# Selective-scan layer, recurrent context attention, and routed expert feed-forward

A Trainium2 kernel in raw Bass, and a series of changes to it. Each change is traced through the code, then its result is given.

The kernel runs three stages in turn: a selective-scan layer over groups of four batches, a three-iteration recurrent attention over a context, and a feed-forward stage with routed experts. In the middle stage, 16 groups of four batches give 48 units; each compute engine runs its own loop over n and works on some of the units n + 1 to n - 3, while finished groups go through normalisation, routing and ranking at offsets given by `post`. The Pool engine scatters each token's row into `xs`, sorted by expert, and the expert stage then reads tiles of 256 rows through six buffers. PSUM tensors such as `ps_d`, `ps_rs` and `ps_u` serve several purposes in one iteration, and only counted semaphores order their writers and readers across engines.

## The inputs

The reference program's inputs, by name, type and shape:

~~~text
x: float32 [64, 128, 128]
ctx_1024: float32 [64, 77, 128]
L0_attn_W_in: float32 [128, 512]
L0_attn_conv_w: float32 [256, 4]
L0_attn_conv_b: float32 [256]
L0_attn_W_x: float32 [256, 96]
L0_attn_W_dt: float32 [64, 256]
L0_attn_b_dt: float32 [256]
L0_attn_A_log: float32 [256, 16]
L0_attn_D: float32 [256]
L0_attn_W_out: float32 [256, 128]
L0_xattn_Wq: float32 [128, 128]
L0_xattn_Wk: float32 [128, 128]
L0_xattn_Wv: float32 [128, 128]
L0_xattn_gru_wih: float32 [384, 128]
L0_xattn_gru_whh: float32 [384, 128]
L0_xattn_gru_bih: float32 [384]
L0_xattn_gru_bhh: float32 [384]
L0_xattn_slot_norm_w: float32 [128]
L0_xattn_input_norm_w: float32 [128]
L0_ffn_Wr: float32 [128, 8]
L0_ffn_br: float32 [8]
L0_ffn_W1: float32 [8, 128, 512]
L0_ffn_W2: float32 [8, 512, 128]
~~~

## The kernel

This version passes the check below. Parts that the changes do not touch are left out, as marked.

~~~python
from contextlib import ExitStack
import concourse.bass as bass
from concourse import mybir
ALU = mybir.AluOpType
ACT = mybir.ActivationFunctionType
F32 = mybir.dt.float32
BF16 = mybir.dt.bfloat16
I32 = mybir.dt.int32
AX_X = mybir.AxisListType.X
P = 128
GB = 4
T = GB * P
HUGE = 1.0e30
LN_EPS = 1e-5
RMS_EPS = 1e-6
ROWS = 256
XROW = P + 2
SPARE = 2048
NOWHERE = 1.0e6
def after(count_per_group, k, g):
    return g * count_per_group + (k + 1)
def need(eng, sem, value):
    if isinstance(value, int) and value <= 0:
        return
    eng.wait_ge(sem, value)
def hold(eng, sem, value, passed):
    eng.wait_ge(sem, value)
    eng.sem_inc(passed, 1)
def places(nc, stage):
    def sb(name, shape, dt=F32):
        return stage.enter_context(nc.sbuf_tensor(name, shape, dt))
    def psum(name, shape, dt=F32):
        return stage.enter_context(nc.psum_tensor(name, shape, dt))
    def sem(name):
        return stage.enter_context(nc.semaphore(name))
    return sb, psum, sem
def build_program(nc, t, out):
    x, ctx_in = t["x"], t["ctx_1024"]
    B, L, D = x.shape
    DI = t["L0_attn_D"].shape[0]
    NS = t["L0_attn_A_log"].shape[1]
    R = t["L0_attn_W_dt"].shape[0]
    C = DI // P
    NG = B // GB
    NT = B * L
    assert L == P and D == P and C == 2 and R + 2 * NS == 96 and T == 512 and NG % 2 == 0
    NE = t["L0_ffn_Wr"].shape[1]
    xs = nc.dram_tensor("sorted_x", [NE * NT + SPARE, XROW], F32).ap()
    with ExitStack() as stack:
        ident = stack.enter_context(nc.sbuf_tensor("ident", [P, P], F32))
        base = stack.enter_context(nc.sbuf_tensor("base", [P, NE], F32))
        base_start = stack.enter_context(nc.sbuf_tensor("base_start", [P, NE], F32))
        e_index = stack.enter_context(nc.sbuf_tensor("e_index", [P, NE], F32))
        scattered = [stack.enter_context(nc.semaphore(f"scattered{k}")) for k in range(2)]
        last_dest = [stack.enter_context(nc.semaphore(f"last_dest{k}")) for k in range(2)]
        last_rows = [stack.enter_context(nc.semaphore(f"last_rows{k}")) for k in range(2)]
        row = [stack.enter_context(nc.sbuf_tensor(f"row{k}", [P, GB, XROW], F32)) for k in range(4)]
        dest_f = [stack.enter_context(nc.sbuf_tensor(f"dest_f{k}", [P, GB], F32)) for k in range(4)]
        dest = [stack.enter_context(nc.sbuf_tensor(f"dest{k}", [P, GB], I32)) for k in range(4)]
        pieces = row, dest_f, dest, scattered, last_dest, last_rows
        with ExitStack() as first_two:
            M = ctx_in.shape[1]
            x1T = first_two.enter_context(nc.sbuf_tensor("x1T", [P, NT], F32))
            whhT = first_two.enter_context(nc.sbuf_tensor("whhT", [P, 3 * P], F32))
            kq_rows = nc.dram_tensor("kq_rows", [NG, P, GB * M], F32).ap()
            vw_rows = nc.dram_tensor("vw_rows", [NG, GB * M, 3 * P], F32).ap()
            kq_stored = first_two.enter_context(nc.semaphore("kq_stored"))
            vw_stored = first_two.enter_context(nc.semaphore("vw_stored"))
# ... lines 69 to 75 left out
def mamba_stage(nc, t, sb, psum, sem, x1T, ident, made, NG, NS, C, R):
    KW = t["L0_attn_conv_w"].shape[1]
    XW = R + 2 * NS
    U = NS * C
    POOL_FEEDS = [3, 7, 11, 15]
    DVE_FEEDS = [n for n in range(NS) if n not in POOL_FEEDS]
    RING = 4
    DA_RING = 3
    PAIRS = NS // 2
    SLOTS = 4
    M = t["ctx_1024"].shape[1]
    SCALE = float(P) ** -0.5
# ... lines 88 to 131 left out
    bc_dram = nc.dram_tensor("bc_rows", [2, 2, NS, T], F32).ap()
# ... lines 133 to 169 left out
    NW = 9
    MISC_PRE = ["xT", "xb0", "xb1", "dbl", "dt0", "dt1"]
    UNITS = ["P", "K", "V0", "V1", "V2"]
    UNIT_ROWS = [min(P, GB * M - k * P) for k in range(3)]
    PE_UNIT = {5: "P", 9: "K", 13: "V0", 14: "V1", 15: "V2"}
    ACT_UNIT = {6: "P", 10: "K", 14: "V0", 15: "V1"}
    BANK = {"P": 0, "K": 1, "V0": 0, "V1": 0, "V2": 0, "xT": 1, "z0": 1, "xb0": 0, "xb1": 1, "z1": 0, "dbl": 1, "dt0": 0, "dt1": 1, "out": 0, "var": 1}
    ACT_PRE = ["xT", "xb0", "xb1", "dbl", "relu0", "abs0", "relu1", "abs1", "exp", "ln"]
    ACT_TAIL = ["cent", "sq", "lnv", "rstd"]
    POOL_PRE = ["dt", "dtx", "first"]
    PE_SLOT = {0: ["xT"], 1: ["xb0"], 2: ["xb1"], 5: ["dbl"], 7: ["dt0", "dt1"]}
    ACT_SLOT = {1: ["xT"], 4: ["xb0", "xb1"], 6: ["dbl"], 8: ["relu0", "abs0", "relu1", "abs1"], 9: ["exp", "ln"]}
    POOL_SLOT = {10: ["dt"], 11: ["dtx", "first"]}
    def misc(name, g):
        return after(len(MISC_PRE), MISC_PRE.index(name), g)
    def apre(name, g):
        return after(len(ACT_PRE), ACT_PRE.index(name), g)
    def atail(name, g):
        return after(len(ACT_TAIL), ACT_TAIL.index(name), g)
# ... lines 189 to 391 left out
        def root(g):
            act.wait_ge(act_tail, atail("lnv", g))
            act.activation(ps_misc[BANK["var"]][:], lnv[:], ACT.Exp, scale=-0.5).then_inc(act_tail, 1)
# ... lines 395 to 469 left out
    def _(dve):
        dve.wait_ge(w_loaded, 16 * NW)
        dve.wait_ge(consts_pool, 4)
        for k in range(KW):
            dve.tensor_tensor(w_conv[:, k], w_in[:, 0:C * P], conv_row[:, :, k], ALU.mult).then_inc(w_scaled, 1)
        dve.tensor_scalar_add(centre[:], ident[:], -1.0 / P).then_inc(w_scaled, 1)
        for c in range(C):
            dve.tensor_scalar(d_diag[:, c], ident[:], d_col[:, c:c + 1], None, ALU.mult).then_inc(w_scaled, 1)
        dve.wait_ge(w_scaled, KW + 3)
        dve.tensor_reduce(w_mean[:], w_out[:], AX_X, ALU.add).then_inc(w_scaled, 1)
        dve.wait_ge(w_scaled, KW + 4)
        dve.tensor_scalar_mul(w_mean[:], w_mean[:], 1.0 / P).then_inc(w_scaled, 1)
        dve.wait_ge(w_scaled, KW + 5)
        for c in range(C):
            dve.tensor_scalar(w_out[:, c], w_out[:, c], w_mean[:, c:c + 1], None, ALU.subtract).then_inc(w_scaled, 1)
        def gated(g):
            dve.wait_ge(y_added, after(NS, NS - 1, g))
            need(dve, tail_full, after(2, 0, g - 1))
            dve.wait_ge(z_gated, after(C, C - 1, g))
            dve.tensor_tensor(yz[:], ps_y[:], sz[:], ALU.mult).then_inc(yz_ready, 1)
        def normed(g):
            dve.wait_ge(act_tail, atail("rstd", g))
            dve.tensor_tensor(x_slot(g), cent[:], ps_misc[BANK["var"]][:], ALU.mult).then_inc(x1_ready, 1)
        def feed(g, par, n):
            if n == 0:
                dve.wait_ge(pool_pre, ppre("dtx", g))
            dve.wait_ge(b_copied, fed_count(DVE_FEEDS, g, n))
            need(dve, state_ready, after(U, n * C + C - 1, g) - RING * C)
            dve.tensor_tensor(inp[:, n % RING], dtx[:, par], over_c(ps_b[:]), ALU.mult).then_inc(dve_fed, 1)
        def scan(g, par, n, c):
            u = n * C + c
            dve.wait_ge(da_ready, after(U, u, g))
            if c == 0 and n in POOL_FEEDS:
                dve.wait_ge(pool_fed, fed_count(POOL_FEEDS, g, n))
            if c == 0 and n in DVE_FEEDS:
                dve.wait_ge(dve_fed, fed_count(DVE_FEEDS, g, n))
            if c == 0:
                need(dve, hc_ready, after(NS, n, g) - RING)
            dve.tensor_tensor_scan(state[:, n % RING, c], ps_da[u % DA_RING][:], inp[:, n % RING, c], 0.0, ALU.mult, ALU.add).then_inc(state_ready, 1)
        feed(0, 0, 0)
        def group(g, par, first, last):
            for n in range(NS):
                if n + 1 in DVE_FEEDS:
                    feed(g, par, n + 1)
                elif n == NS - 1 and not last:
                    feed(g + 1, 1 - par, 0)
                scan(g, par, n, 0)
                scan(g, par, n, 1)
                if not first and n == 2:
                    gated(g - 1)
                if not first and n == 15:
                    normed(g - 1)
        over_groups(dve, group)
        gated(NG - 1)
        normed(NG - 1)
# ... lines 525 to 658 left out
ITERS = 3
def slot_stage(nc, t, sb, psum, sem, x1T, ident, made, xs, pieces, base, base_start, e_index, NG):
    M = t["ctx_1024"].shape[1]
    NQ = NG // 2
    SCALE = float(P) ** -0.5
    RING = 8
    row, dest_f, dest, scattered, last_dest, last_rows = pieces
    whhT, kq_rows, vw_rows, kq_stored, vw_stored = made
    NE = t["L0_ffn_Wr"].shape[1]
    CAP = (xs.shape[0] - SPARE) // NE
    PER = CAP // (NQ * P)
# ... lines 670 to 672 left out
    FOUR = 4
    units = [(q * FOUR + k, j) for q in range(NG // FOUR) for j in range(ITERS) for k in range(FOUR)]
    place_of = {unit: n for n, unit in enumerate(units)}
    N = len(units)
    ROUND = FOUR * ITERS
# ... lines 678 to 681 left out
    LAST = N + 9
    END = NG - FOUR
# ... lines 684 to 747 left out
    COUNT_AT = 2 * (P + NE)
    def count_bank(g):
        return ps_u[:, COUNT_AT:] if g < END else ps_r
    MOMENTS = ["stats", "mv"]
    CHOICE = ["top", "less", "cand", "which", "hot", "upto"]
    RANKS = ["based", "base", "chosen", "dest_f"]
    END_LOGITS = ["veps", "scaled", "logits"]
    LOGITS = ["veps", "rstd", "scaled", "logits"]
    LABELS = ["gate", "id", "next_id"]
    MAXIMA = ["s", "mx", "nmx"]
    INVERSE = ["rse", "rser"]
    STATE = ["keep", "mix", "h"]
# ... lines 760 to 813 left out
    def ev(names, name, n):
        return after(len(names), names.index(name), n)
    def live(n):
        return 0 <= n < N
    def post(n, late):
        return ready.get(n - late)
    def h_in(n):
# ... lines 821 to 900 left out
    def _(pool):
# ... lines 902 to 905 left out
        pool.memset(pad_rows[:], 0.0).then_inc(const2, 1)
        pool.iota(e_index[:], pattern=[[1, NE]], base=0, channel_multiplier=0, allow_small_or_imprecise_dtypes=True).then_inc(const2, 1)
        pool.iota(base[:], pattern=[[CAP, NE]], base=0, channel_multiplier=0, allow_small_or_imprecise_dtypes=True).then_inc(const2, 1)
        pool.iota(base_start[:], pattern=[[CAP, NE]], base=0, channel_multiplier=0, allow_small_or_imprecise_dtypes=True).then_inc(const2, 1)
        for k in range(2):
            pool.iota(ids[:, k], pattern=[[P, GB]], base=k * T, channel_multiplier=1, allow_small_or_imprecise_dtypes=True).then_inc(const2, 1)
        pool.memset(not_after[:], 0.0).then_inc(const2, 1)
        for k in range(2):
# ... lines 914 to 917 left out
        pool.memset(pad_rows[:, :, P + 1:P + 2], NOWHERE).then_inc(const2, 1)
        pool.affine_select(out=not_after[:], in_=not_after[:], compare_op=ALU.is_gt, fill=-1.0, base=0,
                           pattern=[[1, P]], channel_multiplier=-1).then_inc(const2, 1)
        pool.wait_ge(const2, 18)
        def root_ctx(g):
            k, turn = g % 2, g // 2
            hold(pool, ctx_sumsq[k], turn * GB + GB, passed2[1])
            if g >= RING:
                hold(pool, weighed, place_of[g - RING, ITERS - 1] + 1, passed2[1])
            pool.tensor_scalar_add(ctx_r[:, g % RING], ctx_ss[:, k], RMS_EPS).then_inc(ctx_root[k], 1)
            hold(pool, ctx_root[k], 2 * turn + 1, passed2[1])
            pool.tensor_tensor(ctx_r[:, g % RING], ctx_r[:, g % RING], m_half[0:M], ALU.pow).then_inc(ctx_root[k], 1)
        def root(n):
            pool.wait_ge(meaned, n + 1)
            pool.tensor_tensor(rs[n % 2][:], ms[n % 2][:], m_half[:], ALU.pow).then_inc(rooted, 1)
        def halve(n):
            wait_h(pool, n)
            need(pool, state_made, ev(STATE, "keep", n - 2))
            pool.tensor_scalar(half[n % 2][:], h_in(n), 0.5, None, ALU.mult).then_inc(halved, 1)
        def residual(g):
            hold(pool, state_made, ev(STATE, "h", place_of[g, ITERS - 1]), passed2[1])
            need(pool, u_full, g - 1)
            pool.tensor_tensor(res2[g % 2][:], h[g % RING][:], x1T[:, g * T:(g + 1) * T], ALU.add).then_inc(summed, 1)
        def over_e(ap):
            return ap.rearrange("p (b o) -> p b o", o=1).broadcast_to([P, GB, NE])
        def logits(g):
            k = g % 2
            hold(pool, moments_made, ev(MOMENTS, "mv", g), passed2[1])
            pool.tensor_scalar_add(rstd2[k][:], mv2[k][:, :, 1], LN_EPS).then_inc(logits_made, 1)
            hold(pool, logits_made, ev(LOGITS, "veps", g), passed2[1])
            need(pool, routed, g - 1)
            pool.tensor_tensor(rstd2[k][:], rstd2[k][:], m_half[:], ALU.pow).then_inc(logits_made, 1)
            hold(pool, logits_made, ev(LOGITS, "rstd", g), passed2[1])
            pool.tensor_tensor(lg[k][:], tok[k][:, :, P:], over_e(rstd2[k][:]), ALU.mult).then_inc(logits_made, 1)
            hold(pool, logits_made, ev(LOGITS, "scaled", g), passed2[1])
            pool.tensor_tensor(lg[k][:], lg[k][:], b_r[:].rearrange("p (o e) -> p o e", o=1).broadcast_to([P, GB, NE]), ALU.add).then_inc(logits_made, 1)
        def end_root(g):
            k = g % 2
            pool.wait_ge(end_logits, ev(END_LOGITS, "veps", g - END))
            pool.tensor_tensor(rstd2[k][:], rstd2[k][:], m_half[:], ALU.pow).then_inc(end_rooted, 1)
        def normed(g):
            k = g % 2
            hold(pool, scattered[k], 16 * GB * (g // 2), passed2[1])
            for b in range(GB):
                ins = pool.tensor_scalar(row[k][:, b, 0:P], tok[k][:, b, 0:P], mv2[k][:, b, 0:1], rstd2[k][:, b:b + 1], ALU.subtract, ALU.mult)
            ins.then_inc(rows_done, 1)
        def labels(g):
            k = g % 2
            hold(pool, choice_made, ev(CHOICE, "top", g), passed2[1])
            pool.tensor_scalar(row[k][:, :, P], top[k][:], 0.5, 0.5, ALU.mult, ALU.add).then_inc(labels_made, 1)
            pool.tensor_copy(row[k][:, :, P + 1], ids[:, k]).then_inc(labels_made, 1)
            hold(pool, labels_made, ev(LABELS, "id", g), passed2[1])
            pool.tensor_scalar_add(ids[:, k], ids[:, k], float(2 * T)).then_inc(labels_made, 1)
        def last_labels(g):
            k, r = g % 2, kept_row(g)
            hold(pool, choice_made, ev(CHOICE, "top", g), passed2[1])
            pool.tensor_scalar(row[r][:, :, P], top[k][:], 0.5, 0.5, ALU.mult, ALU.add).then_inc(last_rows[k], 1)
            pool.tensor_copy(row[r][:, :, P + 1], ids[:, k]).then_inc(last_rows[k], 1)
        def scatter(g):
            k = g % 2
            hold(pool, ranks_made, ev(RANKS, "dest_f", g), passed2[1])
            pool.tensor_copy(dest[k][:], dest_f[k][:]).then_inc(dest_cast, 1)
            hold(pool, padded, (g // 2) * 16 + 16, passed2[1])
            hold(pool, dest_cast, g + 1, passed2[1])
            if g >= END:
                hold(pool, end_rows, g - END + 1, passed2[1])
            for b in range(GB):
                pool.indirect_dma_start(xs, bass.IndirectOffsetOnAxis(ap=dest[k][:, b:b + 1], axis=0), row[k][:, b, :], None).then_inc(scattered[k], 16)
        for n in range(LAST):
            if live(n):
                root(n)
            if n == 0:
                root_ctx(0)
            if live(n - 2):
                halve(n - 2)
            g = post(n, 0)
            if g is not None and g < END:
                residual(g)
            g = post(n, 5)
            if g is not None and g >= END:
                labels(g) if g < NG - 2 else last_labels(g)
            g = post(n, 6)
            if g is not None and g < NG - 2:
                scatter(g)
            g = post(n, 4)
            if g is not None and g < END:
                normed(g)
            g = post(n, 2)
            if g is not None:
                logits(g) if g < END else end_root(g)
            g = post(n, 5)
            if g is not None and g < END:
                labels(g)
            for g in ctx_roots(n):
                root_ctx(g)
        pool.wait_ge(padded, NQ * 16)
    @blk.scalar
    def _(act):
        def sum_ctx(g, batches):
            k, turn = g % 2, g // 2
            act.wait_ge(ctx_loaded[k], 16 * turn + 16)
            need(act, ctx_root[k], 2 * turn)
            for b in batches:
                act.activation(ctx_sq[:, k, b], ctx[:, k, b], ACT.Square, scale=SCALE, accum_out=ctx_ss[:, k, b:b + 1]).then_inc(ctx_sumsq[k], 1)
        def square(n):
            wait_h(act, n)
            need(act, ssq_full, n - 1)
# ... lines 1025 to 1035 left out
        def gate_hn(n):
            act.wait_ge(hn_full, n + 1)
            need(act, reset_done, n)
            act.activation(hnb[:], ps_hn[:], ACT.Identity, bias=bias[:, 2:3], scale=0.5).then_inc(hn_read, 1)
# ... lines 1040 to 1049 left out
        def read_u(g, part):
            act.wait_ge(u_full, g + 1)
            need(act, rows_done, min(g - 1, END))
            need(act, end_rows, g - 1 - END)
            bank = ps_u if part == 0 else ps_rs
            act.copy(tok[g % 2][:, 2 * part:2 * part + 2].rearrange("p b d -> p (b d)"), bank[:, 0:2 * (P + NE)]).then_inc(u_read, 1)
        def route_tanh(g):
            if g < END:
                act.wait_ge(logits_made, ev(LOGITS, "logits", g))
            else:
                act.wait_ge(end_logits, ev(END_LOGITS, "logits", g - END))
            need(act, choice_made, ev(CHOICE, "less", g - 2))
            act.activation(route[g % 2][:], lg[g % 2][:], ACT.Tanh, scale=0.5).then_inc(routed, 1)
# ... lines 1063 to 1066 left out
        for n in range(LAST):
            if live(n - 3):
                gate_new(n - 3)
            if live(n):
                copy_scores(n)
            if live(n - 2):
                gate_hn(n - 2)
                gate_r(n - 2)
            if live(n + 1):
                square(n + 1)
            if live(n):
                exps(n)
            g = post(n, 1)
            if g is not None:
                read_u(g, 0)
                read_u(g, 1)
            if live(n - 2):
                gate_z(n - 2)
            g = post(n, 3)
            if g is not None:
                route_tanh(g)
            for g, batches in ctx_parts(n):
                sum_ctx(g, batches)
    @blk.vector
    def _(dve):
# ... lines 1092 to 1094 left out
        def maxima(n):
            g, j = units[n]
            p = n % 2
            dve.wait_ge(scored, n + 1)
            dve.wait_ge(spread_full, n + 1)
            dve.tensor_tensor(sc[p][:], sc[p][:], ps_rs[0:M], ALU.mult).then_inc(maxima_made, 1)
            hold(dve, maxima_made, ev(MAXIMA, "s", n), passed2[0])
            dve.reduce_max(mx[p][:], sc[p][:].rearrange("m (b s) -> m b s", b=GB), AX_X).then_inc(maxima_made, 1)
            dve.wait_ge(maxima_made, ev(MAXIMA, "mx", n))
            if j == 0:
                hold(dve, ctx_root[g % 2], 2 * (g // 2) + 2, passed2[0])
            dve.scalar_tensor_tensor(nmx[p][:], mx[p][:], -1.0, ctx_r[:, g % RING], ALU.mult, ALU.mult).then_inc(maxima_made, 1)
        def normaliser(n):
# ... lines 1108 to 1112 left out
            dve.tensor_tensor(rser[p][:], rse[p][0:M], ctx_r[:, g % RING], ALU.mult).then_inc(inverse_made, 1)
        def denominators(n):
            dve.wait_ge(den_full, n + 1)
            dve.reciprocal(rdn[n % 2][:], ps_d[:, 0:GB]).then_inc(shared, 1)
# ... lines 1117 to 1124 left out
        def reset(n):
            dve.wait_ge(hn_read, n + 1)
            dve.wait_ge(r_read, n + 1)
            dve.scalar_tensor_tensor(rh[:], tr[:], 1.0, hnb[:], ALU.add, ALU.mult).then_inc(reset_done, 1)
# ... lines 1129 to 1145 left out
        def end_residual(g):
            dve.wait_ge(u_full, g - 1)
            dve.wait_ge(state_made, ev(STATE, "h", place_of[g, ITERS - 1]))
            dve.tensor_tensor(res2[g % 2][:], h[g % RING][:], x1T[:, g * T:(g + 1) * T], ALU.add).then_inc(end_summed, 1)
        def statistics(g):
# ... lines 1151 to 1154 left out
            ins.then_inc(moments_made, 1)
            hold(dve, moments_made, ev(MOMENTS, "stats", g), passed2[0])
            for b in range(GB):
                ins = dve.bn_aggr(mv2[k][:, b], stats2[k][:, b])
# ... lines 1159 to 1163 left out
        def end_veps(g):
            k = g % 2
            hold(dve, moments_made, ev(MOMENTS, "mv", g), passed2[0])
            dve.tensor_scalar_add(rstd2[k][:], mv2[k][:, :, 1], LN_EPS).then_inc(end_logits, 1)
        def end_scaled(g):
            k = g % 2
            dve.wait_ge(end_rooted, g - END + 1)
            need(dve, routed, g - 1)
            dve.tensor_tensor(lg[k][:], tok[k][:, :, P:], over_e(rstd2[k][:]), ALU.mult).then_inc(end_logits, 1)
            hold(dve, end_logits, ev(END_LOGITS, "scaled", g - END), passed2[0])
            dve.tensor_tensor(lg[k][:], lg[k][:], over_b(b_r[:]), ALU.add).then_inc(end_logits, 1)
        def end_norm(g):
# ... lines 1176 to 1178 left out
            for b in range(GB):
                ins = dve.tensor_scalar(row[r][:, b, 0:P], tok[k][:, b, 0:P], mv2[k][:, b, 0:1], rstd2[k][:, b:b + 1], ALU.subtract, ALU.mult)
            ins.then_inc(end_rows, 1)
            if g >= NG - 2:
                dve.wait_ge(end_rows, g - END + 1)
                dve.sem_inc(last_rows[k], 1)
        def highest(g):
# ... lines 1186 to 1188 left out
            dve.reduce_max(top[k][:], route[k][:], AX_X).then_inc(choice_made, 1)
            hold(dve, choice_made, ev(CHOICE, "top", g), passed2[0])
            dve.tensor_tensor(cand[k][:], route[k][:], over_e(top[k][:]), ALU.is_lt).then_inc(choice_made, 1)
            hold(dve, choice_made, ev(CHOICE, "less", g), passed2[0])
            dve.scalar_tensor_tensor(cand[k][:], cand[k][:], float(NE), over_b(e_index[:]), ALU.mult, ALU.add).then_inc(choice_made, 1)
            hold(dve, choice_made, ev(CHOICE, "cand", g), passed2[0])
            dve.tensor_reduce(which[k][:], cand[k][:], AX_X, ALU.min).then_inc(choice_made, 1)
        def chosen_expert(g):
            k = g % 2
            hold(dve, choice_made, ev(CHOICE, "which", g), passed2[0])
            dve.tensor_tensor(hot[k][:].rearrange("p e b -> p b e"), over_b(e_index[:]), over_e(which[k][:]), ALU.is_equal).then_inc(choice_made, 1)
            flat = "p e b -> p (e b)"
            hold(dve, choice_made, ev(CHOICE, "hot", g), passed2[0])
            dve.tensor_tensor_scan(upto[k][:].rearrange(flat), carry[:].rearrange(flat), hot[k][:].rearrange(flat), 0.0, ALU.mult, ALU.add).then_inc(choice_made, 1)
        def ranks(g):
# ... lines 1204 to 1206 left out
            dve.wait_ge(counted, g + 1)
            dve.tensor_tensor(place[k][:], ranked, base[:].rearrange("p (e o) -> p e o", o=1).broadcast_to([P, NE, GB]), ALU.add).then_inc(ranks_made, 1)
            hold(dve, ranks_made, ev(RANKS, "based", g), passed2[0])
            dve.tensor_tensor(base[:], base[:], counts[:, n:n + NE], ALU.add).then_inc(ranks_made, 1)
        def destinations(g):
            k = g % 2
            hold(dve, ranks_made, ev(RANKS, "base", g), passed2[0])
            dve.tensor_tensor(place[k][:], place[k][:], hot[k][:], ALU.mult).then_inc(ranks_made, 1)
            hold(dve, ranks_made, ev(RANKS, "chosen", g), passed2[0])
            if g < NG - 2:
                need(dve, dest_cast, g - 1)
            dve.tensor_reduce(dest_f[kept_row(g)][:], place[k][:].rearrange("p e b -> p b e"), AX_X, ALU.add).then_inc(ranks_made, 1)
            if g >= NG - 2:
                dve.wait_ge(ranks_made, ev(RANKS, "dest_f", g))
                dve.sem_inc(last_dest[k], 1)
        dve.wait_ge(w_in_place, 16 * 4)
        dve.tensor_tensor(bias[:, 0:2], bih[:, 0:2], bhh[:, 0:2], ALU.add).then_inc(prep_v, 1)
        dve.wait_ge(prep_v, 1)
        dve.tensor_scalar_mul(bias[:, 0:2], bias[:, 0:2], 0.5).then_inc(prep_v, 1)
        dve.tensor_scalar_mul(bias[:, 2:3], bhh[:, 2:3], 0.5).then_inc(prep_v, 1)
        dve.tensor_copy(w_rows[:, 0:P], ident[:]).then_inc(prep_v, 1)
        dve.wait_ge(prep_pe, 1)
        dve.scalar_tensor_tensor(w_rows[:, P:], ps_u[:, 0:NE], -1.0 / P, w_r[:], ALU.mult, ALU.add).then_inc(prep_v, 1)
        dve.wait_ge(const2, 18)
        for n in range(LAST):
            if live(n):
                mean_sq(n)
            g = post(n, 2)
            if g is not None and n < N:
                statistics(g)
                if g >= END:
                    end_veps(g)
            if live(n - 3):
                kept(n - 3)
                mixed(n - 3)
                new_h(n - 3)
            g = post(n, 0)
            if g is not None and g >= END:
                end_residual(g)
            if live(n):
                maxima(n)
            if live(n - 1):
                denominators(n - 1)
            if live(n - 2):
                reset(n - 2)
            if live(n - 1):
                weights(n - 1)
            g = post(n, 5)
            if g is not None:
                ranks(g)
                destinations(g)
            g = post(n, 4)
            if g is not None:
                highest(g)
                chosen_expert(g)
            g = post(n, 3)
            if g is not None and g >= END:
                end_scaled(g)
                end_norm(g)
            g = post(n, 2)
            if g is not None and n >= N:
                statistics(g)
                end_veps(g)
            if live(n):
                normaliser(n)
            if live(n - 2):
                new_in(n - 2)
    @blk.tensor
    def _(pe):
        made_u = [0]
        made_counts = [0]
        def make_u(g, n):
            k = g % 2
            need(pe, u_read, 2 * made_u[0])
            need(pe, ranks_made, ev(RANKS, "base", min(made_counts[0], END) - 1))
            pe.wait_ge(maxima_made, ev(MAXIMA, "s", min(n, N - 1)))
            if g < END:
                pe.wait_ge(summed, g + 1)
            else:
                pe.wait_ge(end_summed, g - END + 1)
            for b in range(GB):
                at_col = (b % 2) * (P + NE)
                bank = ps_u if b < 2 else ps_rs
                ins = pe.matmul(bank[:, at_col:at_col + P + NE], res2[k][:, b * P:(b + 1) * P], w_rows[:], start=True, stop=True)
            ins.then_inc(u_full, 1)
            made_u[0] += 1
        def count(g):
            k, n = g % 2, NE * GB
            counts = count_bank(g)
            if g < END:
                need(pe, u_read, 2 * made_u[0])
            else:
                need(pe, r_read, N)
                need(pe, ranks_made, ev(RANKS, "base", g - 1))
            pe.wait_ge(choice_made, ev(CHOICE, "upto", g))
            ranked = counts[:, 0:n]
            pe.matmul(ranked, not_after[:], hot[k][:].rearrange("p e b -> p (e b)"), start=True, stop=False, skip_group_check=True)
            pe.matmul(ranked, ones[:], upto[k][:].rearrange("p e b -> p (e b)"), start=False, stop=True, skip_group_check=True)
            pe.matmul(counts[:, n:n + NE], ones[:], upto[k][:, :, GB - 1], start=True, stop=True).then_inc(counted, 1)
            made_counts[0] += 1
        def ssq(n):
            pe.wait_ge(squared, n + 1)
            need(pe, weighed, n - 1)
            for b in range(GB):
                ins = pe.matmul(ps_d[:, b:b + 1], columns(sq[n % 2], b), mean_one[:], start=True, stop=True)
            ins.then_inc(ssq_full, 1)
        def scores(n):
            g, j = units[n]
            need(pe, scored, n)
            if j == 0:
                pe.wait_ge(kq_loaded[g % RING], 16 * (g // RING) + 16)
            for b in range(GB):
                ins = pe.matmul(ps_s[0:M, b * P:(b + 1) * P], kq[:, g % RING, b * M:(b + 1) * M], columns(h_in(n), b), start=True, stop=True)
            ins.then_inc(scores_full, 1)
        def root_spread(n):
            pe.wait_ge(rooted, n + 1)
            need(pe, maxima_made, ev(MAXIMA, "s", n - 1))
            need(pe, u_read, 2 * made_u[0])
            for b in range(GB):
                ins = pe.transpose(ps_rs[0:M, b * P:(b + 1) * P], rs[n % 2][:, b:b + 1].broadcast_to([P, M]), ident[:])
            ins.then_inc(spread_full, 1)
        def den(n):
            p = n % 2
            pe.wait_ge(inverse_made, ev(INVERSE, "rse", n))
            pe.wait_ge(meaned, min(n + 2, N))
            for b in range(GB):
                ins = pe.matmul(ps_d[:, b:b + 1], columns(ex[p], b), rse[p][:, b:b + 1], start=True, stop=True)
            ins.then_inc(den_full, 1)
        def den_spread(n):
            pe.wait_ge(shared, n + 1)
            for b in range(GB):
                ins = pe.transpose(ps_d[0:M, b * P:(b + 1) * P], rdn[n % 2][:, b:b + 1].broadcast_to([P, M]), ident[:])
            ins.then_inc(share_full, 1)
        def gate_hn(n):
            need(pe, hn_read, n)
            pe.matmul(ps_hn[:], whhT[:, 2 * P:], h_in(n), start=True, stop=True).then_inc(hn_full, 1)
        def gate_h(n, k, bank, read):
            need(pe, read, n)
            pe.matmul(bank[:], whhT[:, k * P:(k + 1) * P], h_in(n), start=True, stop=False, skip_group_check=True)
        def gate_x(n, k, bank, full, adds):
            g, j = units[n]
            if j == 0 and k == 0:
                pe.wait_ge(vw_loaded[g % RING], 16 * (g // RING) + 16)
            pe.wait_ge(weighed, n + 1)
            for b in range(GB):
                ins = pe.matmul(bank[:, b * P:(b + 1) * P], vw[:, g % RING, b, k * P:(k + 1) * P], at[n % 2][:, b * P:(b + 1) * P],
                                start=not adds, stop=not adds or b == GB - 1, skip_group_check=True)
            ins.then_inc(full, 1)
        pe.wait_ge(const2, 2)
        ssq(0)
        scores(0)
        pe.wait_ge(const2, 18)
        pe.wait_ge(w_in_place, 16 * 4)
        pe.matmul(ps_u[:, 0:NE], ones[:], w_r[:], start=True, stop=True).then_inc(prep_pe, 1)
        for n in range(LAST):
            if live(n - 2):
                gate_hn(n - 2)
                gate_h(n - 2, 0, ps_r, r_read)
                gate_x(n - 2, 0, ps_r, r_full, True)
            g = post(n, 5)
            if g is not None:
                count(g)
            if live(n):
                root_spread(n)
            if live(n - 1):
                den(n - 1)
            if live(n - 2):
                gate_h(n - 2, 1, ps_z, z_read)
            if live(n - 1):
                den_spread(n - 1)
            g = post(n, 1)
            if g is not None:
                if g == 0:
                    pe.wait_ge(prep_v, 5)
                make_u(g, n)
            if live(n - 2):
                gate_x(n - 2, 1, ps_z, z_full, True)
                need(pe, pre_done, n - 2)
                gate_x(n - 2, 2, ps_xn, xn_full, False)
            if live(n + 1):
                ssq(n + 1)
                scores(n + 1)
    block.__exit__(None, None, None)
def expert_stage(nc, t, sb, psum, sem, ident, xs, pieces, base, base_start, e_index, out):
    NE = t["L0_ffn_Wr"].shape[1]
    FF = t["L0_ffn_W1"].shape[2]
    FC = FF // P
    B = out.shape[0]
    NQ = B // (2 * GB)
    NT = B * P
    NJ = (NT + NE * (ROWS - 1)) // ROWS
    HALVES = ROWS // P
    NBUF = 6
    PEEL = 9
    row, dest_f, dest, scattered, last_dest, last_rows = pieces
    row, dest_f, dest = row[2:], dest_f[2:], dest[2:]
    assert NBUF % 2 == 0 and (NJ - PEEL) % NBUF == 0 and PEEL % 2 == 1 and PEEL >= NBUF and FC == 4
    w1 = sb("w1", [P, NBUF, FF])
    w2 = sb("w2", [P, NBUF, FC, P])
    xrow = sb("xrow", [P, NBUF, HALVES, XROW])
    xcol = sb("xcol", [P, 2, ROWS])
    act_h = sb("act_h", [P, 2, FC, ROWS])
    total = sb("total", [P, NBUF, HALVES, P])
    target = sb("target", [P, NBUF, HALVES], I32)
    orow = sb("orow", [P, NBUF, HALVES, P])
    stats3 = sb("stats3", [P, NBUF, HALVES, 6])
    mv3 = sb("mv3", [P, NBUF, HALVES, 2])
    veps3 = sb("veps3", [P, NBUF, HALVES])
    rstd3 = sb("rstd3", [P, NBUF, HALVES])
    shift3 = sb("shift3", [P, NBUF, HALVES])
    m_half3 = sb("m_half3", [P, 2, HALVES])
    all_ones = sb("all_ones", [P, NE])
    j_index = sb("j_index", [P, NJ])
    count_f = sb("count_f", [P, NE])
    count_i = sb("count_i", [P, NE], I32)
    tiles = sb("tiles", [P, NE])
    tiles_end = sb("tiles_end", [P, NE])
# ... lines 1424 to 1451 left out
    N_STEPS = 15
    AHEAD = 3
# ... lines 1454 to 1465 left out
    def earlier(buf, turn, back):
        return (buf - back) % NBUF, turn if buf >= back else turn - 1
    def within(j, back):
        return not isinstance(j, int) or back <= j < NJ + back
    def width(j):
        return min(2, NJ - j) if isinstance(j, int) else 2
    @blk.sync
    def _(sp):
        sp.wait_ge(step, N_STEPS)
        def load_rows(j, buf):
            r = sp.value_load(first_row[0:1, bass.ds(j, 1)], min_val=0, max_val=xs.shape[0] - ROWS)
            sp.dma_start(xrow[:, buf], xs[bass.ds(r, ROWS)].rearrange("(s p) d -> p s d", p=P)).then_inc(rows_in[buf], 16)
        def load_weights(j, buf):
            e = sp.value_load(expert[0:1, bass.ds(j, 1)], min_val=0, max_val=NE - 1)
            sp.dma_start(w1[:, buf], t["L0_ffn_W1"][bass.ds(e, 1)].rearrange("e d f -> d (e f)")).then_inc(weights_in[buf], 16)
            sp.dma_start(w2[:, buf], t["L0_ffn_W2"][bass.ds(e, 1)].rearrange("e (c p) d -> p (e c) d", p=P)).then_inc(weights_in[buf], 16)
        def tile(j, buf, turn, half):
            need(sp, summed, j - (NBUF - 1))
            load_rows(j, buf)
            if not isinstance(j, int) or j >= AHEAD:
                load_weights(j, buf)
        for j in range(AHEAD):
            load_weights(j, j)
        for lane in range(2):
            sp.wait_ge(scattered[lane], 16 * GB * NQ)
        over_tiles(sp, tile, 0)
    @blk.gpsimd
    def _(pool):
        pool.memset(m_half3[:], -0.5).then_inc(const3, 1)
        pool.memset(all_ones[:], 1.0).then_inc(const3, 1)
        pool.iota(j_index[:], pattern=[[1, NJ]], base=0, channel_multiplier=0, allow_small_or_imprecise_dtypes=True).then_inc(const3, 1)
        for lane in range(2):
            pool.wait_ge(last_dest[lane], 1)
            pool.tensor_copy(dest[lane][:], dest_f[lane][:]).then_inc(last_dest[lane], 1)
            hold(pool, last_dest[lane], 2, passed3)
            hold(pool, last_rows[lane], 3, passed3)
            for b in range(GB):
                pool.indirect_dma_start(xs, bass.IndirectOffsetOnAxis(ap=dest[lane][:, b:b + 1], axis=0), row[lane][:, b, :], None).then_inc(scattered[lane], 16)
        pool.wait_ge(const3, 3)
        def root(j, buf, pair):
            pool.wait_ge(veps_done, pair + 1)
            w = width(j)
            pool.tensor_tensor(rstd3[:, buf:buf + w], veps3[:, buf:buf + w], m_half3[:, 0:w], ALU.pow).then_inc(rooted3, 1)
        def store(j, buf):
            hold(pool, row_done, j + 1, passed3)
            for s in range(HALVES):
                pool.indirect_dma_start(out_rows, bass.IndirectOffsetOnAxis(ap=target[:, buf, s:s + 1], axis=0), orow[:, buf, s], None,
                                        bounds_check=NT - 1, oob_is_err=False).then_inc(out_stored[buf], 16)
        def tile(j, buf, turn, half):
            if buf % 2 == 0 and within(j, 4):
                root(j - 4, earlier(buf, turn, 4)[0], half - 2)
            if within(j, 6):
                store(j - 6, earlier(buf, turn, 6)[0])
        over_tiles(pool, tile, 6)
        for buf in range(NBUF):
            pool.wait_ge(out_stored[buf], 16 * HALVES * len(range(buf, NJ, NBUF)))
    @blk.scalar
    def _(act):
        def normalised(j, buf, turn, pair):
            if buf % 2 == 0:
                act.wait_ge(shifted, pair + 1)
            need(act, out_stored[buf], turn * (16 * HALVES))
            for s in range(HALVES):
                ins = act.activation(orow[:, buf, s], total[:, buf, s], ACT.Identity, bias=shift3[:, buf, s:s + 1], scale=rstd3[:, buf, s:s + 1])
            ins.then_inc(row_done, 1)
        def tile(j, buf, turn, half):
            par = buf % 2
            if within(j, 0):
                for m in range(2):
                    act.wait_ge(h_full, j * 2 + m + 1)
                    if m == 0:
                        need(act, y_full, j - 1)
                    act.activation(act_h[:, par, 2 * m:2 * m + 2].rearrange("p c r -> p (c r)"), ps_h[par][m][:], ACT.Gelu).then_inc(h_act, 1)
            if within(j, 5):
                last, last_turn = earlier(buf, turn, 5)
                normalised(j - 5, last, last_turn, half - 2)
        over_tiles(act, tile, 5)
# ... lines 1543 to 1613 left out
    def _(pe):
        def transposed(j, buf, turn):
            par = buf % 2
            pe.wait_ge(rows_in[buf], turn * 16 + 16)
            need(pe, xcol_read, j - 1)
            for s in range(HALVES):
                ins = pe.transpose(ps_t[par][:, s * P:(s + 1) * P], xrow[:, buf, s, 0:P], ident[:])
            ins.then_inc(xcol_full, 1)
        def up(j, buf, turn):
            par = buf % 2
            pe.wait_ge(xcol_read, j + 1)
            pe.wait_ge(weights_in[buf], turn * 32 + 32)
            for m in range(2):
                need(pe, h_act, j * 2 - 4 + m + 1)
                for k in range(2):
                    c = 2 * m + k
                    ins = pe.matmul(ps_h[par][m][:, k * ROWS:(k + 1) * ROWS], w1[:, buf, c * P:(c + 1) * P], xcol[:, par], start=True, stop=True)
                ins.then_inc(h_full, 1)
        def down(j, buf):
            par = buf % 2
            pe.wait_ge(h_act, j * 2 + 2)
            need(pe, summed, j - 1)
            for s in range(HALVES):
                for c in range(FC):
                    ins = pe.matmul(ps_yy[par][:, s * P:(s + 1) * P], act_h[:, par, c, s * P:(s + 1) * P], w2[:, buf, c], start=c == 0, stop=c == FC - 1)
            ins.then_inc(y_full, 1)
        def tile(j, buf, turn, half):
            if within(j, 0):
                transposed(j, buf, turn)
            if within(j, 1):
                up(j - 1, *earlier(buf, turn, 1))
            if within(j, 2):
                down(j - 2, earlier(buf, turn, 2)[0])
        over_tiles(pe, tile, 2)
    block.__exit__(None, None, None)
_INS = ['x', 'ctx_1024', 'L0_attn_W_in', 'L0_attn_conv_w', 'L0_attn_conv_b', 'L0_attn_W_x', 'L0_attn_W_dt',
# ... lines 1650 to 1652 left out
def kernel(**inputs):
# ... lines 1654 to 1659 left out
    for name in _INS:
        a = np.ascontiguousarray(inputs[name])
        arrays[f"in_{name}"] = a
        tensors[name] = nc.dram_tensor(f"in_{name}", a.shape, mb.dt.from_np(a.dtype), kind="ExternalInput").ap()
    out = nc.dram_tensor("out_x", OUT_SHAPE, F32, kind="ExternalOutput").ap()
# ... lines 1665 to 1667 left out
OUT_SHAPE = (64, 128, 128)
~~~

## The check

Each version is built for the chip and then run in the instruction-level simulator with its race detector on. The run must end, and the outputs must be finite and agree with the reference within bounds. A version can fail by a data race (a PSUM bank conflict among them), a semaphore race, a deadlock, NaN or inf, wrong values, a read of memory that it has not written, or a refusal by the build. The simulator fills memory that was never written with NaN and refuses most reads of bytes that still belong to an earlier tile.

## Change 1, to the kernel above

~~~diff
--- before.py
+++ after.py
@@ -1372,17 +1372,22 @@
                 den(n - 1)
             if live(n - 2):
                 gate_h(n - 2, 1, ps_z, z_read)
-            if live(n - 1):
-                den_spread(n - 1)
             g = post(n, 1)
             if g is not None:
                 if g == 0:
                     pe.wait_ge(prep_v, 5)
-                make_u(g, n)
+                make_u(g, 0)
+            if live(n - 1):
+                den_spread(n - 1)
             if live(n - 2):
                 gate_x(n - 2, 1, ps_z, z_full, True)
                 need(pe, pre_done, n - 2)
                 gate_x(n - 2, 2, ps_xn, xn_full, False)
+            if g is not None:
+                make_u(g, 1)
+            g = post(n, 4)
+            if g is not None:
+                count(g)
             if live(n + 1):
                 ssq(n + 1)
                 scores(n + 1)
@@ -1399,7 +1404,6 @@
     NBUF = 6
     PEEL = 9
     row, dest_f, dest, scattered, last_dest, last_rows = pieces
-    row, dest_f, dest = row[2:], dest_f[2:], dest[2:]
     assert NBUF % 2 == 0 and (NJ - PEEL) % NBUF == 0 and PEEL % 2 == 1 and PEEL >= NBUF and FC == 4
     w1 = sb("w1", [P, NBUF, FF])
     w2 = sb("w2", [P, NBUF, FC, P])
~~~

This change calls `make_u` twice per group around `den_spread` and `gate_x`, adds a `count` at `post(n, 4)`, and lets `expert_stage` use `row`, `dest_f` and `dest` unsliced. Two things are to be checked: whether the last scatters read the buffers that `kept_row` had filled, and whether each `u_read` value `make_u` waits for is reached by a `read_u` of the right group.

`expert_stage` scatters `row[lane]` by `dest[lane]`. Unsliced, lanes 0 and 1 are the buffers `scatter` uses; the passing kernel takes 2 and 3, where the last two groups were kept, so those groups would miss `xs`. At the other place, two `make_u` calls per group make `make_u(1, 0)` wait for `u_read` 4 where group 0's copies give 2.

Both faults follow the call `make_u(0, 0)`. Its second argument feeds `pe.wait_ge(maxima_made, ev(MAXIMA, "s", min(n, N - 1)))`, which now waits for 1 instead of 3n + 1. Group 0 ends at place 8 and leaves `h[0]` to group 8, whose first place is 24, so unit n is live: `root_spread(n)` has just filled `ps_rs`, and `maxima(n)` multiplies by `ps_rs[0:M]`.

The `summed` wait reaches back only to `new_h(8)`. `den(n - 1)` waits for `normaliser(n - 1)` and `mean_sq(n)`, both before `maxima(n)`. `den_spread(n - 1)`, whose `shared` wait lay behind `maxima(n)`, now comes later. The matmuls for b = 2 and 3 write `ps_rs` unordered with the vector engine's read, a data race.

Verdict: it fails with a data race.

Result: the version failed with a data race.

~~~text
PsumBankConflict: PSUM bank conflict (core 0): DVE READ(ps_rs) and the earlier PE WRITE(ps_rs) both use PSUM bank 1, partitions 0-31, and nothing orders them: the earlier instruction is PE instruction #1442 and engine DVE is only synchronized with PE instructions through #1433. Two engines may not access one 2048-byte PSUM bank within the same 32-partition quadrant at the same time, reads included and whether or not their bytes overlap (here partitions 0-127 on PE and 0-76 on DVE): the bank is one single-ported RAM per partition and the hardware does not arbitrate. On trn2 the NEFF runs to completion and NRT reports TRAINIUM_NC_ERROR_TYPE_PSUM_COLLISION (NRT_EXEC_COMPLETED_WITH_ERR, code 1004), a colliding read can return corrupted data and a colliding Activation or DVE write is mostly dropped; measured for every pairing of a PE write, an Activation read or write and a DVE read or write in one block, clean across quadrants and across banks. Order the two with a semaphore wait, or put them on different banks. (neuron-cc's scheduler fences such pairs, in a pass concourse does not run; Tile serializes the accesses to each PSUM bank.)
[cut]
~~~

## Change 2, to the kernel above

~~~diff
--- before.py
+++ after.py
@@ -979,8 +979,6 @@
             pool.tensor_copy(dest[k][:], dest_f[k][:]).then_inc(dest_cast, 1)
             hold(pool, padded, (g // 2) * 16 + 16, passed2[1])
             hold(pool, dest_cast, g + 1, passed2[1])
-            if g >= END:
-                hold(pool, end_rows, g - END + 1, passed2[1])
             for b in range(GB):
                 pool.indirect_dma_start(xs, bass.IndirectOffsetOnAxis(ap=dest[k][:, b:b + 1], axis=0), row[k][:, b, :], None).then_inc(scattered[k], 16)
         for n in range(LAST):
@@ -988,19 +986,17 @@
                 root(n)
             if n == 0:
                 root_ctx(0)
+                root_ctx(1)
             if live(n - 2):
                 halve(n - 2)
             g = post(n, 0)
-            if g is not None and g < END:
+            if g is not None and g < NG - 1:
                 residual(g)
-            g = post(n, 5)
-            if g is not None and g >= END:
-                labels(g) if g < NG - 2 else last_labels(g)
             g = post(n, 6)
             if g is not None and g < NG - 2:
                 scatter(g)
             g = post(n, 4)
-            if g is not None and g < END:
+            if g is not None and g < NG - 2:
                 normed(g)
             g = post(n, 2)
             if g is not None:
@@ -1274,11 +1270,10 @@
     @blk.tensor
     def _(pe):
         made_u = [0]
-        made_counts = [0]
         def make_u(g, n):
             k = g % 2
             need(pe, u_read, 2 * made_u[0])
-            need(pe, ranks_made, ev(RANKS, "base", min(made_counts[0], END) - 1))
+            need(pe, ranks_made, ev(RANKS, "base", min(g, END) - 2))
             pe.wait_ge(maxima_made, ev(MAXIMA, "s", min(n, N - 1)))
             if g < END:
                 pe.wait_ge(summed, g + 1)
@@ -1303,7 +1298,6 @@
             pe.matmul(ranked, not_after[:], hot[k][:].rearrange("p e b -> p (e b)"), start=True, stop=False, skip_group_check=True)
             pe.matmul(ranked, ones[:], upto[k][:].rearrange("p e b -> p (e b)"), start=False, stop=True, skip_group_check=True)
             pe.matmul(counts[:, n:n + NE], ones[:], upto[k][:, :, GB - 1], start=True, stop=True).then_inc(counted, 1)
-            made_counts[0] += 1
         def ssq(n):
             pe.wait_ge(squared, n + 1)
             need(pe, weighed, n - 1)
@@ -1363,9 +1357,6 @@
                 gate_hn(n - 2)
                 gate_h(n - 2, 0, ps_r, r_read)
                 gate_x(n - 2, 0, ps_r, r_full, True)
-            g = post(n, 5)
-            if g is not None:
-                count(g)
             if live(n):
                 root_spread(n)
             if live(n - 1):
@@ -1383,6 +1374,9 @@
                 gate_x(n - 2, 1, ps_z, z_full, True)
                 need(pe, pre_done, n - 2)
                 gate_x(n - 2, 2, ps_xn, xn_full, False)
+            g = post(n, 4)
+            if g is not None:
+                count(g)
             if live(n + 1):
                 ssq(n + 1)
                 scores(n + 1)
~~~

This change gives the Pool more `residual` and `normed` groups, drops its label calls for the groups from `END` on and a wait on `end_rows`, adds `root_ctx(1)`, and issues `count` earlier. Two things are to be checked: whether each `res2` buffer is written by one engine at a time, ordered with `make_u`, and whether `last_rows` reaches the 3 that `expert_stage` waits for.

`residual(g)` on the Pool writes `res2[g % 2]` and now runs up to group 14, while `end_residual(g)` on the vector engine still writes it from `END` = 12. `make_u` waits there for `end_summed` and not for `summed`, so groups 12 to 14 have two unordered writers. For `last_rows[k]`, `last_labels` gave two increments and `dve.sem_inc(last_rows[k], 1)` gives one. With no call left the count stops at 1, and `hold(pool, last_rows[lane], 3, passed3)` would never end.

Group 12 starts at place 36; `root_ctx(1)` comes first. In the passing kernel `maxima` for group 1 holds on `ctx_root[1]` 2, and only `root_ctx(0)` is called by name, so the loop over `ctx_roots(n)` calls `root_ctx(1)`. Now it runs twice. The loop's call stands in iteration 0 or 1, since `root(2)` waits for `meaned` 3 and `mean_sq(2)` follows `maxima(1)`, so nothing between the two runs waits for `ctx_root[1]` 2. The second run finds `ctx_sumsq[1]` at 4, and its `tensor_scalar_add` rewrites `ctx_r[:, 1]` with no wait for the first run's `pow`: a race.

By the GPSIMD page each core takes its partitions of both writes in turn, so this pair alone may do no harm on a chip. `maxima`, released at 2, can however read the sum instead of the root.

Verdict: it fails with a data race.

Result: the version failed with a data race.

~~~text
RaceCondition: Single-core race (core 0)
WRITE(ctx_r) without proper synchronization with prior op WRITE(ctx_r) which is Pool instruction #400, but this WRITE is only synchronized with Pool instructions through #399.
Prior Instruction I-8993 :  PL TensorTensor out=[dt.float32@ctx_r_set+4:[[32, 77], [1, 4]]] in=[dt.float32@ctx_r_set+4:[[32, 77], [1, 4]], dt.float32@m_half_set:[[4, 77], [1, 4]]] op=AluOpType.pow  update:S[ctx_root1]++1
Current Instruction I-8998 :  PL TensorScalarPtr out=[dt.float32@ctx_r_set+4:[[32, 77], [1, 4]]] in=[dt.float32@ctx_ss_set+4:[[8, 77], [1, 4]], 0.000001] op0=AluOpType.add reverse0=False op1=AluOpType.bypass reverse1=False apply_transpose=False is_tensor_scalar_addr=False is_scalar_tensor_tensor=False is_tensor_tensor_scan=False negate_second_output=False  update:S[ctx_root1]++1
~~~

## Change 3, to the kernel above

~~~diff
--- before.py
+++ after.py
@@ -1243,10 +1243,10 @@
             g = post(n, 0)
             if g is not None and g >= END:
                 end_residual(g)
+            if live(n - 1):
+                denominators(n - 1)
             if live(n):
                 maxima(n)
-            if live(n - 1):
-                denominators(n - 1)
             if live(n - 2):
                 reset(n - 2)
             if live(n - 1):
@@ -1361,6 +1361,9 @@
         for n in range(LAST):
             if live(n - 2):
                 gate_hn(n - 2)
+            if live(n - 1):
+                den(n - 1)
+            if live(n - 2):
                 gate_h(n - 2, 0, ps_r, r_read)
                 gate_x(n - 2, 0, ps_r, r_full, True)
             g = post(n, 5)
@@ -1369,11 +1372,9 @@
             if live(n):
                 root_spread(n)
             if live(n - 1):
-                den(n - 1)
+                den_spread(n - 1)
             if live(n - 2):
                 gate_h(n - 2, 1, ps_z, z_read)
-            if live(n - 1):
-                den_spread(n - 1)
             g = post(n, 1)
             if g is not None:
                 if g == 0:
~~~

This change issues `den(n - 1)` and `den_spread(n - 1)` earlier in the tensor engine's loop and places `denominators(n - 1)` ahead of `maxima(n)` on the vector engine. Two things are to be checked: whether the waits of `den` and `den_spread` need nothing that the tensor engine issues after them, and whether every read of `ps_d` by `mean_sq` and `denominators` ends before the next write there.

`den(n - 1)` waits for `inverse_made` 2n - 1 and `meaned` min(n + 1, N). The first comes from `normaliser(n - 1)`, in the vector engine's iteration n - 1. The second comes from `mean_sq(n)`, the first call of iteration n, for which `ssq(n)` was issued at the end of tensor iteration n - 1. What `den` now overtakes, `gate_h` and `gate_x` for `ps_r`, `count` and `root_spread(n)`, serves `reset(n - 2)`, `ranks` and `maxima(n)`, all later in that iteration. `den_spread(n - 1)` waits for `shared` n; `denominators(n - 1)` itself waits for `den_full` n, which `den(n - 1)` raises before `root_spread(n)`. The one call it overtakes, `gate_h(n - 2, 1, ps_z, z_read)`, raises no semaphore. No wait depends on later tensor work.

The writers of `ps_d` keep the order `ssq(n)`, `den(n - 1)`, `den_spread(n - 1)`, `ssq(n + 1)`. `den(n - 1)` starts after `meaned` n + 1, so `mean_sq(n)` has finished. `den_spread(n - 1)` starts after `shared` n, which the reciprocal itself raises. `ssq(n + 1)` starts after `weighed` n, which `weights(n - 1)` raises. In iteration N no `ssq(N)` has come before `den(N - 1)`, but its `inverse_made` wait is met by `normaliser(N - 1)`, which follows `weights(N - 2)` in the vector engine's queue. Every read is closed before the next write.

Verdict: it passes the check.

Result: the version passed the check.
